# A change to a kernel

A Trainium2 kernel in raw Bass. Each change is traced through the code before it is run; then its result is given, and at the end why.

## The inputs

From the reference program:

~~~python
kernel_name = 'mk_xattn_ffn_d1_seqx_r8_200a4c'
~~~

The reference program's inputs, by name, type and shape:

~~~text
x: float32 [4, 256, 128]
ctx_1024: float32 [4, 256, 128]
L0_ffn_gate_w: float32 [128, 8]
L0_ffn_gate_b: float32 [8]
L0_ffn_w1: float32 [8, 128, 512]
L0_ffn_w3: float32 [8, 128, 512]
L0_ffn_w2: float32 [8, 512, 128]
~~~

## The kernel

This version passes the check below. Parts that the changes do not touch are left out, as marked.

~~~python
from contextlib import ExitStack
import numpy as np
import concourse.bass as bass
from concourse import mybir
P = 128
BATCH, SEQ, D = 4, 256, 128
HEADS, HEAD_DIM = 16, 8
EXPERTS, FFN, TOP_K = 8, 512, 2
EPS = 1e-5
TILES = BATCH * SEQ // P
TPB = SEQ // P
GROUPS = HEADS // 4
ROWS = 32
QK_COLS = 3 * HEAD_DIM
MAX_COL = QK_COLS + 4
VCOLS = HEAD_DIM + 1
VHIGH = 4 * VCOLS
VROWS = 2 * VHIGH
HALF = HEADS // 2
SCORE_COLS = SEQ + P
FT = FFN // P
TOKENS = BATCH * SEQ
CHUNK = 512
CHUNKS = TOKENS // CHUNK
UNITS = 2 * CHUNKS * FT
LAG = 4
def constants():
    def high(a):
        bits = np.ascontiguousarray(a, np.float32).view(np.uint32).astype(np.uint64)
        return ((bits + 0x800) & 0xFFFFF000).astype(np.uint32).view(np.float32)
    slope = np.cumprod(np.full(HEADS, 2.0 ** (-8.0 / HEADS), np.float32), dtype=np.float32)
    token = np.arange(SEQ, dtype=np.float32).reshape(TPB, P).T[:, :, None]
    q = np.zeros((P, TPB, HEADS, 8), np.float32)
    k = np.zeros((P, TPB, HEADS, 8), np.float32)
    down = (-token * slope).astype(np.float32)
    q[..., 0], q[..., 1] = high(slope), slope - high(slope)
    q[..., 2], q[..., 3] = high(down), down - high(down)
    k[..., 0] = k[..., 1] = token
    k[..., 2:6] = 1.0
    p = np.arange(P)
    fold = (p[:, None] % VHIGH == np.arange(VHIGH)) & (p[:, None] < VROWS)
    return np.concatenate([np.eye(P), np.where(p[None, :] > p[:, None], -1e30, 0.0),
                           np.where(p[:, None] > p[None, :], -1e30, 0.0),
                           q.reshape(P, -1), k.reshape(P, -1), fold], 1).astype(np.float32)
def build(nc, x, ctx_in, gate_w, gate_b, w1, w3, w2, consts, out, c_dram):
    F32, F32R, BF16 = mybir.dt.float32, mybir.dt.float32r, mybir.dt.bfloat16
    ALU, ACT, AX = mybir.AluOpType, mybir.ActivationFunctionType, mybir.AxisListType
    ds = bass.ds
    with ExitStack() as stack:
        def sb(name, shape, dt=F32):
            return stack.enter_context(nc.sbuf_tensor(name, shape, dt))
        def sem(name):
            return stack.enter_context(nc.semaphore(name))
        n_const = TPB * HEADS * 8
        cf = sb("cf", [P, 3 * P + 2 * n_const + VHIGH])
        ident = cf[:, 0:P]
        q_const = cf[:, 3 * P:3 * P + n_const].rearrange("p (n c) -> p n c", c=8)
        k_const = cf[:, 3 * P + n_const:3 * P + 2 * n_const].rearrange("p (n c) -> p n c", c=8)
        fold = cf[0:VROWS, 3 * P + 2 * n_const:]
        cb = sb("cb", [P, 3, P], BF16)
        x_in = sb("x_in", [P, TILES, D])
        k_in = sb("k_in", [P, TPB, D])
        v_in = sb("v_in", [P, TPB, D])
        gate_sb = sb("gate_sb", [P, EXPERTS])
        bias_sb = sb("bias_sb", [P, EXPERTS])
        w1_sb = sb("w1_sb", [P, EXPERTS * FFN])
        w3_sb = sb("w3_sb", [P, EXPERTS * FFN])
        w2_sb = sb("w2_sb", [P, EXPERTS * FFN])
        bn = sb("bn", [P, TILES, 6])
        stats = sb("stats", [P, TILES * 2])
        veps = sb("veps", [P, TILES])
        power = sb("power", [P, TILES])
        rstd = sb("rstd", [P, TILES])
        q_nat = sb("q_nat", [P, TPB * HEADS, ROWS])
        k_nat = sb("k_nat", [P, TPB * HEADS, ROWS])
        qk_t = sb("qk_t", [P, GROUPS, 2, SEQ], F32R)
        q_max_t = sb("q_max_t", [P, GROUPS, SEQ], F32R)
        neg_max = sb("neg_max", [P, TPB, 4])
        max_nat = sb("max_nat", [P, TPB, 4, ROWS])
        zeros = sb("zeros", [P, TPB * D])
        v_pad = sb("v_pad", [P, TPB * HEADS * VROWS + VROWS], F32R)
        probs = [sb(f"probs{i}", [P, 2, SCORE_COLS]) for i in range(2)]
        p_high = [[sb(f"p_high{i}{h}", [P, 2, SCORE_COLS], F32R) for h in range(2)]
                  for i in range(2)]
        p_low = [[sb(f"p_low{i}{h}", [P, 2, SCORE_COLS], F32R) for h in range(2)]
                 for i in range(2)]
        o_t = sb("o_t", [VROWS, GROUPS, SEQ])
        r_den = sb("r_den", [P, TPB, HALF])
        attn = sb("attn", [P, TPB, HALF, HEAD_DIM])
        x_mid = sb("x_mid", [P, TILES, D])
        x_norm = sb("x_norm", [P, TILES, D])
        xh = sb("xh", [P, TOKENS], F32R)
        xl = sb("xl", [P, TOKENS], F32R)
        gate_hl = sb("gate_hl", [P, 2, EXPERTS], F32R)
        logits = sb("logits", [P, TILES, EXPERTS])
        row = sb("row", [P, TILES])
        prob = sb("prob", [P, TILES, EXPERTS])
        top = sb("top", [P, TILES, 8])
        rest = sb("rest", [P, TILES, EXPERTS])
        comb = sb("comb", [P, EXPERTS, TILES])
        comb_t = sb("comb_t", [P, EXPERTS * TILES])
        comb_all = [sb(f"comb_all{i}", [P, TOKENS]) for i in range(2)]
        wh = [[sb(f"wh{m}_{i}", [P, FFN], F32R) for m in range(3)] for i in range(2)]
        wl = [[sb(f"wl{m}_{i}", [P, FFN], F32R) for m in range(3)] for i in range(2)]
        silu = [sb(f"silu{i}", [P, CHUNK]) for i in range(2)]
        hid = [sb(f"hid{i}", [P, CHUNK]) for i in range(2)]
        hh = [sb(f"hh{i}", [P, CHUNK], F32R) for i in range(4)]
        hl = [sb(f"hl{i}", [P, CHUNK], F32R) for i in range(4)]
        part = [sb(f"part{i}", [P, CHUNK]) for i in range(2)]
        acc = sb("acc", [P, CHUNKS, CHUNK])
        y = x_norm
        banks = stack.enter_context(nc.psum_tensor("banks", [P, 8, 512], F32))
        s1 = banks[:, 0:2]
        s2 = [banks[:, 2:4], banks[:, 4:6]]
        pv = banks[:, 6]
        misc = banks[:, 7]
        g_ps = [banks[:, 0], banks[:, 1]]
        u_ps = [banks[:, 2], banks[:, 3]]
        d_ps = [banks[:, 4], banks[:, 5]]
        k_rows = k_nat[:, :, 0:QK_COLS].rearrange("p n (r c) -> p n r c", c=HEAD_DIM)
        w_sb = (w1_sb, w3_sb, w2_sb)
        first_s1 = ((s1, banks[:, 5:7]), (banks[:, 2:4], s1), (banks[:, 5:7], s1))
        by_sums = pv[:, SEQ:SEQ + TPB * VROWS].rearrange("p (t c) -> p t c", t=TPB)
        in_misc = misc[:, 0:TPB * VROWS].rearrange("p (t c) -> p t c", t=TPB)
        def diagonal(bank):
            return bank.rearrange("p (a b) -> p a b", b=SEQ)[:, :, 0:P]
        const_in = sem("const_in")
        first_in = sem("first_in")
        k_loaded = sem("k_loaded")
        v_loaded = sem("v_loaded")
        rest_in = sem("rest_in")
        gate_in = sem("gate_in")
        w_first_in = sem("w_first_in")
        w_in = sem("w_in")
        comb_out = sem("comb_out")
        comb_in = [sem(f"comb_in{i}") for i in range(2)]
        out_sem = sem("out_sem")
        dve_chain = sem("dve_chain")
        pool_chain = sem("pool_chain")
        masks_ready = sem("masks_ready")
        var_ready = sem("var_ready")
        power_ready = sem("power_ready")
        rstd_ready = sem("rstd_ready")
        q_nat_ready = sem("q_nat_ready")
        k_nat_ready = sem("k_nat_ready")
        v_ready = [sem(f"v_ready{i}") for i in range(2)]
        stacked = sem("stacked")
        stack_kept = sem("stack_kept")
        s1_done = [sem(f"s1_done{i}") for i in range(2)]
        max_done = [sem(f"max_done{i}") for i in range(2)]
        max_split = sem("max_split")
        max_turned = sem("max_turned")
        q_max_ready = sem("q_max_ready")
        s2_done = [sem(f"s2_done{i}") for i in range(2)]
        exp_done = [sem(f"exp_done{i}") for i in range(2)]
        low_done = [sem(f"low_done{i}") for i in range(2)]
        pv_done = [sem(f"pv_done{i}") for i in range(2)]
        pv_kept = sem("pv_kept")
        pv_turned = [sem(f"pv_turned{i}") for i in range(2)]
        attn_done = [sem(f"attn_done{i}") for i in range(2)]
        x_norm_ready = sem("x_norm_ready")
        x_turned = sem("x_turned")
        xh_ready = sem("xh_ready")
        xl_ready = sem("xl_ready")
        gate_ready = sem("gate_ready")
        logits_done = sem("logits_done")
        shifted = sem("shifted")
        gate_exp = sem("gate_exp")
        logits_kept = sem("logits_kept")
        comb_turned = sem("comb_turned")
        k_high = sem("k_high")
        w_first_high = sem("w_first_high")
        w_first = sem("w_first")
        w_high = sem("w_high")
        w_split = [sem(f"w_split{i}") for i in range(2)]
        up_done = sem("up_done")
        silu_done = [sem(f"silu_done{i}") for i in range(2)]
        mul_done = [sem(f"mul_done{i}") for i in range(2)]
        hh_done = [sem(f"hh_done{i}") for i in range(4)]
        hl_done = [sem(f"hl_done{i}") for i in range(4)]
        down_done = [sem(f"down_done{i}") for i in range(4)]
        scaled = [sem(f"scaled{i}") for i in range(2)]
        summed = [sem(f"summed{i}") for i in range(2)]
        y_turned = sem("y_turned")
        y_ready = sem("y_ready")
        def after(n):
            return n + 1
        block = stack.enter_context(nc.Block())
        X_PIECES = ((0, 4), (4, 8))
        FIRST_WEIGHTS = ((0, 0), (0, 1), (0, 2), (1, 0), (1, 1))
        LAST = BATCH - 1
        PAIRS = EXPERTS // 2
        @block.sync
        def _(sp):
            tiled = lambda a: a.rearrange("(n p) d -> p n d", p=P)
            sp.dma_start(x_in[:, 0:TPB], tiled(x)[:, 0:TPB]).then_inc(first_in, 16)
            sp.dma_start(k_in[:], tiled(ctx_in)[:, 0:TPB]).then_inc(k_loaded, 16)
            sp.dma_start(v_in[:], tiled(ctx_in)[:, 0:TPB]).then_inc(v_loaded, 16)
            sp.dma_start(x_in[:, TPB:], tiled(x)[:, TPB:]).then_inc(rest_in, 16)
            sp.dma_start(gate_sb[:], gate_w).then_inc(gate_in, 16)
            sp.dma_start(bias_sb[:], gate_b.partition_broadcast(P)).then_inc(gate_in, 16)
            def load_weights(experts, signal):
                for w_sb_, w in ((w1_sb, w1), (w3_sb, w3)):
                    sp.dma_start(w_sb_[:].rearrange("p (e f) -> p e f", e=EXPERTS)[:, experts],
                                 w.rearrange("e d f -> d e f")[:, experts]).then_inc(signal, 16)
                tiles = slice(experts.start * FT, experts.stop * FT)
                sp.dma_start(w2_sb[:].rearrange("p (n d) -> p n d", d=D)[:, tiles],
                             w2.rearrange("(n p) d -> p n d", p=P)[:, tiles]).then_inc(signal, 16)
            def load_keys(b):
                sp.wait_ge(k_nat_ready, b)
                sp.dma_start(k_in[:], tiled(ctx_in)[:, ds(TPB * b, TPB)]).then_inc(k_loaded, 16)
            def load_values(b):
                sp.wait_ge(v_ready[0], b)
                sp.wait_ge(v_ready[1], b)
                sp.dma_start(v_in[:], tiled(ctx_in)[:, ds(TPB * b, TPB)]).then_inc(v_loaded, 16)
            load_weights(slice(0, 2), w_first_in)
            load_keys(1)
            load_weights(slice(2, EXPERTS), w_in)
            with sp.Fori(1, LAST) as b:
                load_values(b)
                load_keys(b + 1)
            load_values(LAST)
            sp.wait_ge(comb_turned, 1)
            for q in range(P // 32):
                sp.dma_start(c_dram[:, 32 * q:32 * q + 32].rearrange("(c i) j -> i c j", i=32),
                             comb_t[32 * q:32 * q + 32, :].rearrange("i (c j) -> i c j", j=32))\
                    .then_inc(comb_out, 16)
            sp.wait_ge(comb_out, 16 * (P // 32))
            rows = c_dram.rearrange("(e n) t -> e (n t)", e=EXPERTS)
            def load_comb(i, e):
                sp.dma_start(comb_all[i][:], rows[ds(e, 1), :].rearrange("a t -> (a t)")
                             .partition_broadcast(P)).then_inc(comb_in[i], 16)
            for i in range(2):
                load_comb(i, i)
            with sp.Fori(1, PAIRS) as pair:
                for i in range(2):
                    for c in range(CHUNKS):
                        sp.wait_ge(scaled[c], after(2 * pair + (i - 1)))
                    load_comb(i, 2 * pair + i)
            flat = tiled(out)
            half = TILES // 2
            for c in range(2):
                sp.wait_ge(y_ready, c + 1)
                sp.dma_start(flat[:, c * half:(c + 1) * half],
                             y[:, c * half:(c + 1) * half]).then_inc(out_sem, 16)
            sp.wait_ge(out_sem, 32)
        @block.tensor
        def _(pe):
            for s in (*pv_done, *pv_turned, up_done, *down_done):
                pe.sem_inc(s, 1)
            def stack_group(g, bank):
                for nat, at in ((q_nat, 0), (k_nat, SEQ)):
                    for t in range(TPB):
                        src = nat[:, t * HEADS + 4 * g:t * HEADS + 4 * g + 4, :]
                        last = nc.tensor.transpose(bank[:, at + t * P:at + (t + 1) * P],
                                                   src.rearrange("p h r -> p (h r)"), ident)
                last.then_inc(stacked, 1)
            def masked(banks_, mask):
                for j in range(2):
                    nc.tensor.matmul(diagonal(banks_[:, j]), cb[:, 0, :],
                                     mask.unsqueeze(1).broadcast_to([P, 2, P]),
                                     start=True, stop=False, skip_group_check=True)
            def rows_of(half, j):
                return slice(ROWS * (2 * half + j), ROWS * (2 * half + j + 1))
            def scores_for_maxima(g, half, s1=s1):
                masked(s1, cb[:, 1, :])
                for j in range(2):
                    q, k = qk_t[rows_of(half, j), g, 0, :], qk_t[rows_of(half, j), g, 1, :]
                    nc.tensor.matmul(s1[:, j, P:P + SEQ], q[:, P:SEQ], k[:, 0:SEQ],
                                     start=False, stop=False, skip_group_check=True)
                for j in range(2):
                    q, k = qk_t[rows_of(half, j), g, 0, :], qk_t[rows_of(half, j), g, 1, :]
                    last = nc.tensor.matmul(s1[:, j, 0:P], q[:, 0:P], k[:, 0:P],
                                            start=False, stop=True, skip_group_check=True)
                last.then_inc(s1_done[half], 1)
            def scores_for_exp(g, half):
                masked(s2[half], cb[:, 2, :])
                for j in range(2):
                    q, k = q_max_t[rows_of(half, j), g, :], qk_t[rows_of(half, j), g, 1, :]
                    nc.tensor.matmul(s2[half][:, j, 0:SEQ], k[:, 0:P], q[:, 0:SEQ],
                                     start=False, stop=False, skip_group_check=True)
                for j in range(2):
                    q, k = q_max_t[rows_of(half, j), g, :], qk_t[rows_of(half, j), g, 1, :]
                    last = nc.tensor.matmul(s2[half][:, j, SEQ:SEQ + P], k[:, P:SEQ], q[:, P:SEQ],
                                            start=False, stop=True, skip_group_check=True)
                last.then_inc(s2_done[half], 1)
            def values(g, half):
                sums = pv[0:VROWS, 0:SEQ]
                for j in range(2):
                    h = 4 * g + 2 * half + j
                    first, final = 2 * half + j == 0, 2 * half + j == 3
                    for t, cols, to in ((0, slice(0, SEQ), sums),
                                        (1, slice(SEQ, SEQ + P), sums[:, P:SEQ])):
                        own = v_pad[:, (t * HEADS + h) * VROWS:(t * HEADS + h + 1) * VROWS]
                        nc.tensor.matmul(to, own, p_high[g % 2][half][:, j, cols],
                                         start=first and t == 0, stop=False,
                                         skip_group_check=True)
                        last = nc.tensor.matmul(to, own, p_low[g % 2][half][:, j, cols],
                                                start=False, stop=final and t == 1,
                                                skip_group_check=True)
                last.then_inc(pv_done[half], 1)
            def turn_max():
                for t in range(TPB):
                    last = nc.tensor.transpose(misc[:, t * P:(t + 1) * P],
                                               max_nat[:, t].rearrange("p h r -> p (h r)"), ident)
                last.then_inc(max_turned, 1)
            def turn_values(grp, to):
                for t in range(TPB):
                    for i in range(2):
                        last = nc.tensor.matmul(to[:, t, i * VHIGH:(i + 1) * VHIGH],
                                                o_t[:, 2 * grp + i, t * P:(t + 1) * P], fold,
                                                start=True, stop=True)
                last.then_inc(pv_turned[grp], 1)
            def turn_x(tiles):
                for i, t in enumerate(tiles):
                    last = nc.tensor.transpose(misc[:, i * P:(i + 1) * P], x_norm[:, t, :], ident)
                last.then_inc(x_turned, 1)
            pe.wait_ge(const_in, 16)
            pe.wait_ge(q_nat_ready, 1)
            pe.wait_ge(k_nat_ready, 1)
            stack_group(0, misc)
            stack_group(1, banks[:, 2])
            pe.wait_ge(masks_ready, 1)
            pe.wait_ge(stack_kept, 1)
            scores_for_maxima(0, 0)
            stack_group(2, banks[:, 3])
            stack_group(3, banks[:, 4])
            scores_for_maxima(0, 1, first_s1[0][1])
            pe.wait_ge(stack_kept, 3)
            scores_for_maxima(1, 0, first_s1[1][0])
            pe.wait_ge(max_done[0], 1)
            scores_for_maxima(1, 1, first_s1[1][1])
            pe.wait_ge(max_split, 1)
            turn_max()
            pe.wait_ge(max_done[1], 1)
            scores_for_maxima(2, 0, first_s1[2][0])
            pe.wait_ge(max_done[0], 2)
            pe.wait_ge(q_max_ready, 1)
            scores_for_exp(0, 0)
            pe.wait_ge(max_done[1], 2)
            scores_for_maxima(2, 1, first_s1[2][1])
            pe.wait_ge(max_split, 2)
            turn_max()
            pe.wait_ge(max_done[0], 3)
            pe.wait_ge(stack_kept, GROUPS)
            scores_for_exp(0, 1)
            def sequence(b, last_one):
                for g in range(GROUPS):
                    n = 4 * b + g
                    more = [not last_one or g + ahead < GROUPS for ahead in range(4)]
                    if more[1]:
                        pe.wait_ge(q_max_ready, n + 2)
                        pe.wait_ge(exp_done[0], after(n + 1))
                        scores_for_exp((g + 1) % GROUPS, 0)
                    if more[1] and not more[3]:
                        pe.wait_ge(exp_done[1], after(n + 1))
                        scores_for_exp((g + 1) % GROUPS, 1)
                    if more[3]:
                        pe.wait_ge(max_done[1], n + 3)
                        pe.wait_ge(stack_kept, n + 4)
                        scores_for_maxima((g + 3) % GROUPS, 0)
                    pe.wait_ge(pv_kept, after(n))
                    if g == 0:
                        pe.wait_ge(attn_done[1], after(b))
                    if g == 2 and not last_one:
                        pe.wait_ge(attn_done[0], after(b + 1))
                    if last_one and g == 2:
                        pe.wait_ge(q_max_ready, GROUPS * BATCH)
                        turn_values(0, in_misc)
                    if g % 2 == 0:
                        pe.wait_ge(v_ready[g // 2], b + 1)
                    pe.wait_ge(low_done[0], n + 1)
                    values(g, 0)
                    if more[2]:
                        pe.wait_ge(max_split, n + 3)
                        pe.wait_ge(stack_kept, GROUPS * BATCH if last_one else n + 4)
                        turn_max()
                    if more[1] and more[3]:
                        pe.wait_ge(exp_done[1], after(n + 1))
                        scores_for_exp((g + 1) % GROUPS, 1)
                    pe.wait_ge(low_done[1], n + 1)
                    values(g, 1)
                    if more[3]:
                        pe.wait_ge(max_done[0], n + 4)
                        scores_for_maxima((g + 3) % GROUPS, 1)
                    if g % 2 and not last_one:
                        pe.wait_ge(pv_kept, after(n + 1))
                        turn_values(g // 2, by_sums)
                    if not last_one:
                        if g == 0:
                            pe.wait_ge(q_nat_ready, b + 2)
                            pe.wait_ge(k_nat_ready, b + 2)
                        pe.wait_ge(q_max_ready, n + 3)
                        stack_group(g, misc)
                    if last_one and g == 2:
                        pe.wait_ge(attn_done[0], after(b + 1))
                        pe.wait_ge(x_norm_ready, 1)
                        turn_x(range(4))
            def gate(tiles):
                for t in tiles:
                    o = pv[:, 2 * t * EXPERTS:2 * (t + 1) * EXPERTS]
                    at = slice(t * P, (t + 1) * P)
                    nc.tensor.matmul(o, xh[:, at], gate_hl[:].rearrange("p a e -> p (a e)"),
                                     start=True, stop=False, skip_group_check=True)
                    last = nc.tensor.matmul(o[:, 0:EXPERTS], xl[:, at], gate_hl[:, 0, :],
                                            start=False, stop=True, skip_group_check=True)
                return last
            def up(k, base, pair):
                i, c, j = k // (CHUNKS * FT) % 2, k // FT % CHUNKS, k % FT
                n = k % UNITS
                turn = base + k // 2
                if c == 0 and j == 0 and k:
                    pe.wait_ge(w_split[i], after(3 * (pair + k // UNITS - 1 + i) + 1))
                xs = slice(c * CHUNK, (c + 1) * CHUNK)
                js = slice(j * P, (j + 1) * P)
                for m, ps in ((0, g_ps[n % 2]), (1, u_ps[n % 2])):
                    if m == 0:
                        pe.wait_ge(silu_done[n % 2], after(turn))
                    else:
                        if c == 0 and j == 0 and k:
                            pe.wait_ge(w_split[i], after(3 * (pair + k // UNITS - 1 + i) + 2))
                        pe.wait_ge(mul_done[n % 2], after(turn))
                    nc.tensor.matmul(ps, wh[i][m][:, js], xh[:, xs], start=True, stop=False)
                    nc.tensor.matmul(ps, wh[i][m][:, js], xl[:, xs], start=False, stop=False)
                    last = nc.tensor.matmul(ps, wl[i][m][:, js], xh[:, xs], start=False, stop=True)
                last.then_inc(up_done, 1)
            def down(k, pair):
                i, c, j = k // (CHUNKS * FT), k // FT % CHUNKS, k % FT
                if j == 0:
                    pe.wait_ge(scaled[c], after(2 * pair + i))
                    if c == 0:
                        pe.wait_ge(w_split[i], after(3 * (pair + i)))
                pe.wait_ge(hl_done[k % 4], after(UNITS // 4 * pair + k // 4 + 1))
                js = slice(j * P, (j + 1) * P)
                h, l = hh[k % 4][:], hl[k % 4][:]
                nc.tensor.matmul(d_ps[c], wh[i][2][:, js], h, start=j == 0, stop=False)
                nc.tensor.matmul(d_ps[c], wh[i][2][:, js], l, start=False, stop=False)
                nc.tensor.matmul(d_ps[c], wl[i][2][:, js], h, start=False,
                                 stop=j == FT - 1).then_inc(down_done[k % 4], 1)
            def add_turned(c, src, first):
                for t in range(CHUNK // P):
                    last = nc.tensor.matmul(banks[:, 6 + c, t * P:(t + 1) * P],
                                            src[:, t * P:(t + 1) * P], ident,
                                            start=first and t == 0, stop=not first,
                                            skip_group_check=True)
                if not first:
                    last.then_inc(y_turned, 1)
            with pe.Fori(0, LAST) as b:
                sequence(b, False)
            sequence(LAST, True)
            pe.wait_ge(w_first, 2)
            pe.wait_ge(xl_ready, 1)
            pe.wait_ge(exp_done[0], after(GROUPS * BATCH))
            up(0, 0, 0)
            pe.wait_ge(pv_kept, after(GROUPS * BATCH))
            turn_values(1, in_misc)
            up(1, 0, 0)
            pe.wait_ge(gate_ready, 1)
            gate(range(4))
            up(2, 0, 0)
            pe.wait_ge(attn_done[1], after(BATCH))
            pe.wait_ge(x_norm_ready, 2)
            turn_x(range(4, 8))
            up(3, 0, 0)
            pe.wait_ge(xl_ready, 2)
            gate(range(4, 8)).then_inc(logits_done, 1)
            pe.wait_ge(w_first, len(FIRST_WEIGHTS))
            with pe.Fori(0, PAIRS - 1) as pair:
                for k in range(UNITS):
                    up(k + LAG, UNITS // 2 * pair, pair)
                    down(k, pair)
            pair = PAIRS - 1
            for k in range(UNITS):
                if k + LAG < UNITS:
                    up(k + LAG, UNITS // 2 * pair, pair)
                down(k, pair)
                if k == UNITS - 3:
                    pe.wait_ge(summed[0], after(EXPERTS - 1))
                    add_turned(0, acc[:, 0, :], True)
                if k == UNITS - 2:
                    pe.wait_ge(summed[1], after(EXPERTS - 1))
                    add_turned(1, acc[:, 1, :], True)
            for c in range(CHUNKS):
                pe.wait_ge(scaled[c], after(EXPERTS))
                add_turned(c, part[c], False)
        @block.scalar
        def _(act):
            for s in (*exp_done, pv_kept, *silu_done):
                act.sem_inc(s, 1)
            act.dma_start(cf[:], consts).then_inc(const_in, 16)
            act.wait_ge(k_loaded, 16)
            k_src = k_in[:].rearrange("p n (h c) -> p (n h) c", c=HEAD_DIM)
            nc.scalar.activation(k_rows[:, :, 2, :].bitcast(F32R), k_src, ACT.Copy)
            nc.scalar.activation(k_rows[:, :, 0, :].bitcast(F32R), k_src, ACT.Copy)
            act.wait_ge(const_in, 16)
            nc.scalar.activation(k_nat[:, :, QK_COLS:ROWS], k_const, ACT.Copy)\
                .then_inc(k_high, 1)
            def keep_stack(g, bank, count):
                act.wait_ge(stacked, count)
                nc.scalar.activation(qk_t[:, g].rearrange("p a t -> p (a t)"), bank,
                                     ACT.Copy).then_inc(stack_kept, 1)
            def exponentials(g, half, n):
                act.wait_ge(s2_done[half], n + 1)
                if not (isinstance(n, int) and n == 0):
                    act.wait_ge(low_done[half], n)
                    act.wait_ge(pv_done[half], after(n - 1))
                src = s2[half][:, :, 0:SCORE_COLS]
                nc.scalar.activation(probs[half][:], src, ACT.Exp)
                nc.scalar.activation(p_high[g % 2][half][:], src, ACT.Exp)\
                    .then_inc(exp_done[half], 1)
            for g, bank in enumerate((misc, banks[:, 2], banks[:, 3], banks[:, 4])):
                keep_stack(g, bank, g + 1)
            act.wait_ge(w_first_in, 48)
            for i, m in FIRST_WEIGHTS:
                nc.scalar.activation(wh[i][m][:], w_sb[m][:, i * FFN:(i + 1) * FFN], ACT.Copy)\
                    .then_inc(w_first_high, 1)
            for half in range(2):
                exponentials(0, half, 0)
            def keep_sums(g, b, n):
                act.wait_ge(pv_done[1], after(n + 1))
                act.wait_ge(pv_turned[g // 2], after(b))
                nc.scalar.activation(o_t[:, g, :], pv[0:VROWS, 0:SEQ], ACT.Copy)\
                    .then_inc(pv_kept, 1)
            def sequence(b, last_one):
                for g in range(GROUPS):
                    n = 4 * b + g
                    if last_one and g == GROUPS - 1:
                        keep_sums(g, b, n)
                    elif g % 2 and not last_one:
                        exponentials(g + 1, 0, n + 1)
                        keep_sums(g, b, n)
                        exponentials(g + 1, 1, n + 1)
                    else:
                        exponentials(g + 1, 0, n + 1)
                        exponentials(g + 1, 1, n + 1)
                        keep_sums(g, b, n)
                    if not last_one:
                        keep_stack(g, misc, n + GROUPS + 1)
                    if last_one and g == 2:
                        keep_x(0)
            def keep_x(piece):
                act.wait_ge(x_turned, piece + 1)
                lo, hi = X_PIECES[piece]
                nc.scalar.activation(xh[:, lo * P:hi * P], misc[:, 0:(hi - lo) * P],
                                     ACT.Copy).then_inc(xh_ready, 1)
            def silu_unit(k, pair):
                act.wait_ge(up_done, after(UNITS * pair + k + 1))
                act.wait_ge(mul_done[k % 2], after(UNITS // 2 * pair + k // 2))
                nc.scalar.activation(silu[k % 2][:], g_ps[k % 2], ACT.Silu)\
                    .then_inc(silu_done[k % 2], 1)
            def high_unit(k, pair):
                act.wait_ge(mul_done[k % 2], after(UNITS // 2 * pair + k // 2 + 1))
                act.wait_ge(down_done[k % 4], after(UNITS // 4 * pair + k // 4))
                nc.scalar.activation(hh[k % 4][:], hid[k % 2][:], ACT.Copy)\
                    .then_inc(hh_done[k % 4], 1)
            with act.Fori(0, LAST) as b:
                sequence(b, False)
            sequence(LAST, True)
            silu_unit(0, 0)
            silu_unit(1, 0)
# ... lines 561 to 581 left out
        def _(pool):
# ... lines 583 to 585 left out
            def link(ins, base=0):
                pool_steps[0] += 1
                ins.then_inc(pool_chain, 1)
                pool.wait_ge(pool_chain, base + pool_steps[0])
            def none(n):
                return zeros[:, 0:n * HEAD_DIM].rearrange("p (n c) -> p n c", c=HEAD_DIM)
            k_src = k_in[:].rearrange("p n (h c) -> p (n h) c", c=HEAD_DIM)
            def low_keys():
                nc.gpsimd.tensor_tensor(k_rows[:, :, 1, :].bitcast(F32R), k_src,
                                        k_rows[:, :, 0, :], ALU.subtract).then_inc(k_nat_ready, 1)
            def keys(b, base):
                pool.wait_ge(k_loaded, 16 * b + 16)
                nc.gpsimd.tensor_tensor(k_rows[:, :, 2, :].bitcast(F32R), k_src,
                                        none(TPB * HEADS), ALU.add)
                link(nc.gpsimd.tensor_tensor(k_rows[:, :, 0, :].bitcast(F32R), k_src,
                                             none(TPB * HEADS), ALU.add), base)
                low_keys()
            def parts(t, grp, low):
                first = (t * HEADS + grp * HALF) * VROWS + (VHIGH if low else 0)
                flat = v_pad[:, first:first + 4 * (VROWS + VCOLS)]\
                    .rearrange("p (h c) -> p h c", c=VROWS + VCOLS)[:, :, 0:VCOLS]
                flat2 = v_pad[:, first + 4 * VROWS:first + 4 * VROWS + 4 * (VROWS + VCOLS)]\
                    .rearrange("p (h c) -> p h c", c=VROWS + VCOLS)[:, :, 0:VCOLS]
                return flat, flat2
            def value_columns(b, grp, base):
                pool.wait_ge(v_loaded, 16 * b + 16)
                for low in (False, True):
                    for t in range(TPB):
                        for i, dst in enumerate(parts(t, grp, low)):
# ... lines 615 to 628 left out
            def low_probs(g, n):
                pool.wait_ge(exp_done[0], after(n + 1))
                nc.gpsimd.tensor_tensor(p_low[g % 2][0][:], probs[0][:],
                                        p_high[g % 2][0][:].bitcast(F32), ALU.subtract)\
                    .then_inc(low_done[0], 1)
            def low_first(n):
                i, m = FIRST_WEIGHTS[n]
                pool.wait_ge(w_first_high, n + 1)
                nc.gpsimd.tensor_tensor(wl[i][m][:], w_sb[m][:, i * FFN:(i + 1) * FFN],
                                        wh[i][m][:].bitcast(F32), ALU.subtract).then_inc(w_first, 1)
            def inverse_root(tiles, count):
                pool.wait_ge(var_ready, count)
                nc.gpsimd.tensor_tensor(rstd[:, tiles], veps[:, tiles], power[:, tiles], ALU.pow)\
                    .then_inc(rstd_ready, 1)
            nc.gpsimd.memset(power[:], -0.5)
            link(nc.gpsimd.memset(zeros[:], 0.0))
            nc.gpsimd.memset(v_pad[:].bitcast(F32), 0.0).then_inc(pool_chain, 1)
            pool_steps[0] += 1
            inverse_root(slice(0, TPB), 1)
            pool.wait_ge(k_high, 1)
            low_keys()
            pool.wait_ge(pool_chain, 2)
            for t in range(TPB):
                for grp in range(2):
# ... lines 653 to 661 left out
            def sequence(b, last_one, base):
                for g in range(GROUPS):
                    n = 4 * b + g
                    if not last_one and g == 0:
                        pool.wait_ge(stacked, n + GROUPS)
                        keys(b + 1, base)
                    if not (last_one and g == GROUPS - 1):
                        low_probs(g + 1, n + 1)
                    if not last_one and g % 2:
                        pool.wait_ge(pv_done[1], after(n + 1))
                        value_columns(b + 1, g // 2, base)
                    if last_one and g == 1:
                        inverse_root(slice(0, TPB * LAST), 3)
# ... lines 675 to 678 left out
            assert pool_steps[0] == before + 3
            sequence(LAST, True, 0)
            for n in range(3, len(FIRST_WEIGHTS)):
                low_first(n)
            inverse_root(slice(TPB * LAST, TILES), 4)
            def low_unit(k, pair):
                pool.wait_ge(hh_done[k % 4], UNITS // 4 * pair + k // 4 + 1)
                pool.wait_ge(down_done[k % 4], after(UNITS // 4 * pair + k // 4))
                nc.gpsimd.tensor_tensor(hl[k % 4][:], hid[k % 2][:], hh[k % 4][:].bitcast(F32),
                                        ALU.subtract).then_inc(hl_done[k % 4], 1)
            def add_chunk(c, count):
                pool.wait_ge(scaled[c], after(count))
                pool.wait_ge(summed[c], after(count - 1))
                nc.gpsimd.tensor_tensor(acc[:, c, :], acc[:, c, :], part[c][:], ALU.add)\
                    .then_inc(summed[c], 1)
            def experts(pair, last_one):
                for k in range(UNITS):
                    if not (last_one and k + LAG + 2 >= UNITS):
                        low_unit(k + LAG + 2, pair)
                    if k % FT == FT - 1 and not (last_one and k >= UNITS // 2):
                        add_chunk(k // FT % CHUNKS, 2 * pair + k // (FT * CHUNKS) + 1)
            for k in range(LAG + 2):
                low_unit(k, 0)
            with pool.Fori(0, PAIRS - 1) as pair:
                experts(pair, False)
            experts(PAIRS - 1, True)
        @block.vector
        def _(dve):
# ... lines 707 to 709 left out
            def link(ins, base=0):
                steps[0] += 1
                ins.then_inc(dve_chain, 1)
                dve.wait_ge(dve_chain, base + steps[0])
# ... lines 714 to 717 left out
            def tile_sums(src, tiles, base):
                for t in tiles:
                    last = nc.vector.bn_stats(bn[:, t, :], src[:, t, :])
                link(last, base)
            def moments(tiles, scale, base):
                for t in tiles:
                    last = nc.vector.bn_aggr(stats[:, 2 * t:2 * t + 2], bn[:, t, :])
                link(last, base)
                at = slice(tiles[0], tiles[-1] + 1)
                nc.vector.tensor_scalar(veps[:, at], var[:, at], EPS, scale, ALU.add, ALU.mult)\
                    .then_inc(var_ready, 1)
# ... lines 729 to 737 left out
            def x_normalised(tiles):
                for t in tiles:
                    last = nc.vector.tensor_scalar(x_norm[:, t, :], x_in[:, t, :],
                                                   stats[:, 2 * t:2 * t + 1], rstd[:, t:t + 1],
                                                   ALU.subtract, ALU.mult)
                link(last)
            def queries(b_next, base):
                src = x_norm[:, ds(TPB * b_next, TPB), :].rearrange("p n (h c) -> p (n h) c",
                                                                    c=HEAD_DIM)
                rows = q_nat[:, :, 0:QK_COLS].rearrange("p n (r c) -> p n r c", c=HEAD_DIM)
                link(nc.vector.tensor_copy(
                    rows[:, :, 0:2, :].bitcast(F32R),
                    src.unsqueeze(2).broadcast_to([P, TPB * HEADS, 2, HEAD_DIM])), base)
                nc.vector.tensor_tensor(rows[:, :, 2, :].bitcast(F32R), src, rows[:, :, 0, :],
                                        ALU.subtract).then_inc(q_nat_ready, 1)
            def maxima(half, count, s1=s1):
                if half == 0 and not (isinstance(count, int) and count == 1):
                    dve.wait_ge(max_split, count - 1)
                dve.wait_ge(s1_done[half], count)
                hs = slice(2 * half, 2 * half + 2)
                nc.vector.tensor_reduce(neg_max[:, 0, hs], s1[:, :, 0:P], AX.X, ALU.max,
                                        negate=True)
                return nc.vector.tensor_reduce(neg_max[:, 1, hs], s1[:, :, P:P + SEQ], AX.X,
                                               ALU.max, negate=True).then_inc(max_done[half], 1)
            def split_maxima(base, count):
                if not (isinstance(count, int) and count == 1):
                    dve.wait_ge(max_turned, count - 1)
                dve.wait_ge(max_done[0], count)
                dve.wait_ge(max_done[1], count)
                link(nc.vector.tensor_copy(max_nat[:, :, :, MAX_COL].bitcast(F32R), neg_max[:]),
                     base)
                nc.vector.tensor_tensor(max_nat[:, :, :, MAX_COL + 1].bitcast(F32R), neg_max[:],
                                        max_nat[:, :, :, MAX_COL], ALU.subtract)\
                    .then_inc(max_split, 1)
            def place_maxima(g, count):
                dve.wait_ge(max_turned, count)
                dve.wait_ge(stack_kept, count)
                nc.vector.tensor_tensor(q_max_t[:, g, :], misc[:, 0:SEQ],
                                        qk_t[:, g, 0, :].bitcast(F32), ALU.add)\
                    .then_inc(q_max_ready, 1)
            def finish_heads(b, grp, base, turned):
                dve.wait_ge(pv_turned[grp], after(b + 1))
                o = turned.rearrange("p t (h c) -> p t h c", c=VCOLS)
                link(nc.vector.reciprocal(r_den[:], o[:, :, :, HEAD_DIM]), base)
                nc.vector.tensor_tensor(
                    attn[:], o[:, :, :, 0:HEAD_DIM],
                    r_den[:].unsqueeze(3).broadcast_to([P, TPB, HALF, HEAD_DIM]), ALU.mult)\
                    .then_inc(attn_done[grp], 1)
            def add_residual(b, grp):
                dve.wait_ge(attn_done[grp], after(b + 1))
                cols = slice(grp * HALF * HEAD_DIM, (grp + 1) * HALF * HEAD_DIM)
                return nc.vector.tensor_tensor(
                    x_mid[:, ds(TPB * b, TPB), cols], attn[:].rearrange("p t h c -> p t (h c)"),
                    x_in[:, ds(TPB * b, TPB), cols], ALU.add)
            def low_probs(g, n):
                dve.wait_ge(exp_done[1], after(n + 1))
                nc.vector.tensor_tensor(p_low[g % 2][1][:], probs[1][:],
                                        p_high[g % 2][1][:].bitcast(F32), ALU.subtract)\
                    .then_inc(low_done[1], 1)
# ... lines 797 to 808 left out
            x_normalised(range(TPB, TILES))
            def x_mid_normalised(tiles, count):
                dve.wait_ge(rstd_ready, count)
                for t in tiles:
                    last = nc.vector.tensor_scalar(x_norm[:, t, :], x_mid[:, t, :],
                                                   stats[:, 2 * t:2 * t + 1], rstd[:, t:t + 1],
                                                   ALU.subtract, ALU.mult)
                    if t in (3, 7):
                        last.then_inc(x_norm_ready, 1)
            def low_x(piece):
                dve.wait_ge(xh_ready, piece + 1)
                lo, hi = X_PIECES[piece]
                nc.vector.tensor_tensor(xl[:, lo * P:hi * P], misc[:, 0:(hi - lo) * P],
                                        xh[:, lo * P:hi * P].bitcast(F32),
                                        ALU.subtract).then_inc(xl_ready, 1)
            def keep_logits():
                dve.wait_ge(logits_done, 1)
                sums = pv[:, 0:2 * TILES * EXPERTS].rearrange("p (t a e) -> p t a e", t=TILES, a=2)
                link(nc.vector.tensor_tensor(
                    logits[:], sums[:, :, 1],
                    bias_sb[:].unsqueeze(1).broadcast_to([P, TILES, EXPERTS]), ALU.add), base)
                nc.vector.tensor_tensor(logits[:], logits[:], sums[:, :, 0], ALU.add)\
                    .then_inc(logits_kept, 1)
            def sequence(b, last_one, per):
                base = per * b
                for g in range(GROUPS):
                    n = 4 * b + g
                    more = [not last_one or g + ahead < GROUPS for ahead in range(4)]
                    if not last_one and g == 0:
                        dve.wait_ge(stacked, 4 * b + GROUPS)
                    low_probs(g, n)
                    if last_one and g == 2:
                        x_mid_normalised(range(4), 3)
                    if last_one and g == 3:
                        low_x(0)
                        x_mid_normalised(range(4, TPB * LAST), 3)
                    if more[3]:
                        maxima(0, n + 4)
                    if more[2]:
                        place_maxima((g + 2) % GROUPS, n + 3)
                    if not last_one and g == 0:
                        queries(b + 1, base)
                    if last_one and g == 0:
                        dve.wait_ge(q_max_ready, n + 3)
                        tile_sums(x_mid, range(3), base)
                    if more[3]:
                        maxima(1, n + 4)
                        split_maxima(base, n + 4)
                    if not last_one and g % 2:
                        finish_heads(b, g // 2, base, by_sums)
                        last = add_residual(b, g // 2)
                    if last_one and g >= 2:
                        finish_heads(b, g - 2, base, in_misc)
                        last = add_residual(b, g - 2)
                    if last_one and g == 1:
                        tile_sums(x_mid, range(3, TPB * LAST), base)
                        moments(range(TPB * LAST), 1.0, base)
                        dve.wait_ge(gate_in, 32)
                        link(nc.vector.tensor_copy(gate_hl[:, 0, :], gate_sb[:]), base)
                        nc.vector.tensor_tensor(gate_hl[:, 1, :], gate_sb[:],
                                                gate_hl[:, 0, :].bitcast(F32),
                                                ALU.subtract).then_inc(gate_ready, 1)
                return last
            def multiply(k, pair):
                dve.wait_ge(silu_done[k % 2], after(UNITS // 2 * pair + k // 2 + 1))
                dve.wait_ge(hl_done[(k - 2) % 4],
                            after(UNITS // 4 * pair + (k - 2) // 4 + 1))
                nc.vector.tensor_tensor(hid[k % 2][:], silu[k % 2][:], u_ps[k % 2], ALU.mult)\
                    .then_inc(mul_done[k % 2], 1)
            before = steps[0]
            PER = 7
# ... lines 880 to 884 left out
            base = PER * LAST
            link(sequence(LAST, True, PER), base)
            tile_sums(x_mid, range(TPB * LAST, TILES), base)
            moments(range(TPB * LAST, TILES), 1.0, base)
# ... lines 889 to 895 left out
            dve.wait_ge(logits_kept, 1)
            def split_weights(i, m, e, count):
                src = w_sb[m][:, ds(e * FFN, FFN)]
                ins = nc.vector.tensor_copy(wh[i][m][:], src)
                ins.then_inc(w_high, 1)
                dve.wait_ge(w_high, count)
                nc.vector.tensor_tensor(wl[i][m][:], src, wh[i][m][:].bitcast(F32),
                                        ALU.subtract).then_inc(w_split[i], 1)
# ... lines 904 to 929 left out
            def scale(k, pair):
                i, c = k // (CHUNKS * FT), k // FT % CHUNKS
                dve.wait_ge(down_done[k % 4], after(UNITS // 4 * pair + k // 4 + 1))
                dve.wait_ge(comb_in[i], 16 * (pair + 1))
                dve.wait_ge(summed[c], after(2 * pair + i))
                nc.vector.tensor_tensor(part[c][:], d_ps[c],
                                        comb_all[i][:, c * CHUNK:(c + 1) * CHUNK], ALU.mult)\
                    .then_inc(scaled[c], 1)
            def experts(pair, last_one):
                count = 6 * pair
                for k in range(UNITS):
                    if not (last_one and k + LAG + 2 >= UNITS):
                        multiply(k + LAG + 2, pair)
                    if k == 1:
                        dve.wait_ge(down_done[3], after(UNITS // 4 * pair))
                        split_weights(1, 2, 2 * pair + 1, count + 1)
                    if not last_one and k in (5, 6):
                        dve.wait_ge(up_done, after(UNITS * pair + UNITS // 2))
                        split_weights(0, k - 5, 2 * pair + 2, count + k - 3)
                    if not last_one and k == 9:
                        dve.wait_ge(down_done[3], after(UNITS // 4 * pair + UNITS // 8))
                        split_weights(0, 2, 2 * pair + 2, count + 4)
                    if not last_one and k in (12, 13):
                        dve.wait_ge(up_done, after(UNITS * pair + UNITS))
                        split_weights(1, k - 12, 2 * pair + 3, count + k - 7)
                    if k % FT == FT - 1:
                        scale(k, pair)
            dve.wait_ge(w_first_in, 48)
            dve.wait_ge(w_in, 48)
            with dve.Fori(0, PAIRS - 1) as pair:
                experts(pair, False)
            experts(PAIRS - 1, True)
            half = TILES // 2
            for c in range(CHUNKS):
                dve.wait_ge(y_turned, c + 1)
                nc.vector.tensor_tensor(
                    y[:, c * half:(c + 1) * half, :].rearrange("p t d -> p (t d)"),
                    banks[:, 6 + c, :],
                    x_mid[:, c * half:(c + 1) * half, :].rearrange("p t d -> p (t d)"),
                    ALU.add).then_inc(y_ready, 1)
_INS = ["x", "ctx_1024", "L0_ffn_gate_w", "L0_ffn_gate_b", "L0_ffn_w1", "L0_ffn_w3", "L0_ffn_w2"]
def kernel(**inputs):
# ... lines 972 to 979 left out
    args = [nc.dram_tensor(name, a.shape, mybir.dt.from_np(a.dtype), kind="ExternalInput").ap()
            for name, a in arrays.items()]
    out = nc.dram_tensor("out", (TOKENS, D), mybir.dt.float32, kind="ExternalOutput").ap()
    c_dram = nc.dram_tensor("c_dram", (EXPERTS * TILES, P), mybir.dt.float32, kind="Internal").ap()
# ... lines 984 to 987 left out
~~~

## The check

Each version is built for the chip and then run in the instruction-level simulator with its race detector on. The run must end, and the outputs must be finite and agree with the reference within bounds. A version can fail by a data race, a semaphore race, a deadlock, NaN or inf, wrong values, a read of memory that it has not written, or a refusal by the build. The simulator fills memory that was never written with NaN and refuses most reads of bytes that still belong to an earlier tile.

## Change 1, to the kernel above

~~~diff
--- before.py
+++ after.py
@@ -139,7 +139,6 @@
         pool_chain = sem("pool_chain")
         masks_ready = sem("masks_ready")
         var_ready = sem("var_ready")
-        power_ready = sem("power_ready")
         rstd_ready = sem("rstd_ready")
         q_nat_ready = sem("q_nat_ready")
         k_nat_ready = sem("k_nat_ready")
@@ -315,6 +314,13 @@
                 for i, t in enumerate(tiles):
                     last = nc.tensor.transpose(misc[:, i * P:(i + 1) * P], x_norm[:, t, :], ident)
                 last.then_inc(x_turned, 1)
+            def keep_clock(count):
+                for _ in range(count):
+                    nc.tensor.matmul(banks[:, 0, SCORE_COLS:], zeros_b, zeros_b,
+                                     start=True, stop=True, skip_group_check=True)
+            zeros_b = zeros[:, 0:P // 2].bitcast(BF16)
+            pe.wait_ge(pool_chain, 1)
+            keep_clock(1)
             pe.wait_ge(const_in, 16)
             pe.wait_ge(q_nat_ready, 1)
             pe.wait_ge(k_nat_ready, 1)
@@ -330,17 +336,21 @@
             scores_for_maxima(1, 0, first_s1[1][0])
             pe.wait_ge(max_done[0], 1)
             scores_for_maxima(1, 1, first_s1[1][1])
+            keep_clock(8)
             pe.wait_ge(max_split, 1)
             turn_max()
             pe.wait_ge(max_done[1], 1)
             scores_for_maxima(2, 0, first_s1[2][0])
+            keep_clock(6)
             pe.wait_ge(max_done[0], 2)
             pe.wait_ge(q_max_ready, 1)
             scores_for_exp(0, 0)
+            keep_clock(4)
             pe.wait_ge(max_done[1], 2)
             scores_for_maxima(2, 1, first_s1[2][1])
             pe.wait_ge(max_split, 2)
             turn_max()
+            keep_clock(8)
             pe.wait_ge(max_done[0], 3)
             pe.wait_ge(stack_kept, GROUPS)
             scores_for_exp(0, 1)
~~~

### Trace

1. Hunks in order.
 - Hunk 1 deletes the semaphore name `power_ready`.
 - Hunk 2 adds `keep_clock(count)` on PE: `count` matmuls into `banks[:, 0, SCORE_COLS:]`, both operands `zeros_b`. It also adds `pe.wait_ge(pool_chain, 1)` and `keep_clock(1)` before the first stack.
 - Hunk 3 adds `keep_clock(8)` after maxima scores (1,1), 6 after (2,0), 4 after `scores_for_exp(0, 0)`, and 8 after the second `turn_max()`. All touch bank 0.

2. Is `power_ready` still used? No printed line waits on it or increments it. `inverse_root` waits on `var_ready`, and `power` is written by Pool's own memset. Several stretches are left out and decide nothing here. No printed fault.

3. Are the operands legal? `SCORE_COLS` = 256 + 128 = 384, so the output is columns 384..511: 128 fp32 on 128 partitions, inside one 2 KiB bank. `zeros` is `[P, 256]` fp32. `zeros[:, 0:64]` bitcast to BF16 is `[P, 128]`, a fitting stationary and moving operand. The output is fp32 from TensorE. The shapes agree.

4. Who writes `zeros` before PE reads it? `link(nc.gpsimd.memset(zeros[:], 0.0))` increments `pool_chain` on completion, to 1. Pool then waits for that 1 before the `v_pad` memset, which raises it to 2. Only the `zeros` memset can bring the value to 1. No printed line rewrites `zeros`, so later reads see finite zeros. This also closes the question of a semaphore race, and PE waiting on Pool makes no cycle because the `zeros` memset waits for nothing printed from PE.

5. Does `start=True` destroy a score? It clears the written bits over bank 0 but not the data. The first `keep_clock(1)` precedes `scores_for_maxima(0, 0)`, whose `masked` starts again. The 8 after (1,1) follow that group's last matmul. The 6, the 4 and the last 8 also sit between complete groups. The next use of bank 0 begins with `masked(..., start=True)`. Scores reach only column 383, so their bytes stay intact. Values close.

6. Who else uses bank 0 meanwhile? `first_s1[1][1]` is `s1` = banks 0 and 1. Group (1,1) ends with `last.then_inc(s1_done[half], 1)`, raising `s1_done[1]` to 2. DVE's `maxima` waits `dve.wait_ge(s1_done[half], count)` and then reads `s1[:, :, 0:P]` and `s1[:, :, P:P + SEQ]`, including bank 0 on all partitions. The early calls are in left-out lines, but the scores in `s1` can only be consumed by such reads, signalled by `max_done[1]` reaching 2.

7. Does anything order `keep_clock(8)` against that read? PE's last wait before it is `pe.wait_ge(max_done[0], 1)`, which covers the older (0,0) maxima in `s1`. Between the (1,1) matmuls and the eight new ones there is no wait. The signal that DVE's `maxima` waits for, `s1_done[1]`, comes from the matmul immediately in front. PE writes bank 0, columns 384..511, with no wait of its own for DVE's read of bank 0, columns 0..383; whether DVE first waits for something later of PE's lies in left-out lines.

8. Do disjoint columns rescue it? The Trainium skill's PSUM page says two engines on one bank and 32-partition quadrant at once collide even at disjoint columns; the guard must be by bank and quadrant. Both accesses cover all four quadrants. The existing code has waits of this kind: `values` at g = 2 waits `attn_done[0]` although it writes `pv` columns 0..255 and DVE reads `by_sums` from column 256.

9. Remaining places. The 6 follow `pe.wait_ge(max_done[1], 1)`, which covers (0,1) in banks 5 and 6, not (1,1); but `pe.wait_ge(max_split, 1)` says nothing of count 2 either, so the bank 0 read is still open. The 4 follow `max_done[0] >= 2`, covering (1,0); again (1,1) is unguarded. `max_done[1] >= 2` comes only after them. The last 8 follow `scores_for_maxima(2, 1, first_s1[2][1])`, again in `s1`; the wait between is `max_split >= 2`, and that split concerns the second maxima, not the third. DVE's third half-1 read of bank 0 is therefore unordered too.

10. Can the opening `keep_clock(1)` collide? Nothing printed touches bank 0 before `s1_done[0]` reaches 1, and PE's matmuls complete in program order. It closes.

11. Weighing: numbers, operands, initialisation and progress hold. The fault is the unordered PE write against DVE's read of bank 0, as with the 6 of step 9. No semaphore separates the 6 from that read on any schedule. The forecast is a PSUM bank conflict reported as a data race; the remaining doubt is whether the detector judges by bank or by bytes.

Verdict before the run: it fails with a data race (chance of passing: 13 in 100).

### Result

The version failed with a data race.

~~~text
PsumBankConflict: PSUM bank conflict (core 0): DVE READ(banks) and the earlier PE WRITE(banks) both use PSUM bank 0, partitions 0-31, and nothing orders them: the earlier instruction is PE instruction #63 and engine DVE is only synchronized with PE instructions through #51.
Prior Instruction I-216 :  PE Matmult out=[dt.float32@banks_set+384:[[4096, 128], [1, 128]]] in=[dt.bfloat16@zeros_set:[[512, 128], [1, 128]], dt.bfloat16@zeros_set:[[512, 128], [1, 128]]] start_tensor_calc=True stop_tensor_calc=True tile_size=(128, 128) tile_position=(0, 0) 
Current Instruction I-1973 : DVE TensorReduce wait:S[s1_done1]>=2 out=[dt.float32@neg_max_set+2:[[8, 128], [1, 2]]] in=[dt.float32@banks_set:[[4096, 128], [512, 2], [1, 128]]] op=AluOpType.max axis=AxisListType.X negate=True 
~~~

## Trying a fix

Step 9 found this: DVE's `TensorReduce` waiting `s1_done1` >= 2 reads bank 0, ordered only through PE #51, while PE #63, writing `banks` from offset 384, is a later `keep_clock` matmul. All four in-sequence calls get a bank whose readers have finished.

~~~diff
--- before.py
+++ after.py
@@ -317,5 +317,5 @@
             def keep_clock(count):
                 for _ in range(count):
-                    nc.tensor.matmul(banks[:, 0, SCORE_COLS:], zeros_b, zeros_b,
+                    nc.tensor.matmul(banks[:, 4, SCORE_COLS:], zeros_b, zeros_b,
                                      start=True, stop=True, skip_group_check=True)
             zeros_b = zeros[:, 0:P // 2].bitcast(BF16)
@@ -337,4 +337,5 @@
             pe.wait_ge(max_done[0], 1)
             scores_for_maxima(1, 1, first_s1[1][1])
+            pe.wait_ge(stack_kept, GROUPS)
             keep_clock(8)
             pe.wait_ge(max_split, 1)
~~~

Bank 4 holds only `stack_group(3)`, whose ACT read ends by `stack_kept` 4, until `scores_for_exp(0, 1)`, which follows every `keep_clock`. The maxima use banks 0 to 3, 5 and 6. The earlier wait cannot deadlock: all four stacks are issued before it and ACT keeps them without needing maxima. The later `masked` restarts bank 4. Left-out lines and a fault hidden behind the first one remain the risk, and it is small. Chance of passing: 91 in 100.

The patched version passed the check.

The run confirms that bank 4, with `stack_kept` awaited first, clears the reported conflict; the patched version was not run on a chip. The patch cures the fault and keeps all five calls with their counts. PE now waits for ACT's fourth `keep_stack` before the first `keep_clock(8)`. The later `pe.wait_ge(stack_kept, GROUPS)` orders nothing more. No run tested either hunk alone.

## Why change 1 failed

By the Trainium skill's PSUM page, accesses by two engines to one bank and quadrant need ordering even at disjoint columns. Before the change, `pe.wait_ge(max_done[1], 2)` stood between the (1,1) scores and PE's next write to bank 0, in (2,1). On a chip, an actual overlap would raise `PSUM_COLLISION`, and the colliding read would mostly return wrong data.

The trace in hindsight. Steps 6, 8 and 9 decided it: a read behind `s1_done[1]` at 2, no wait for that read before the 6, collision by bank. The result settles step 11's doubt: the detector judges by bank.

Step 10 is false in "Nothing printed touches bank 0 before `s1_done[0]` reaches 1": PE's own `masked` and score matmuls of (0,0) write banks 0 and 1 before that increment. Its conclusion survives, since that is one engine in order.

Step 9 calls the 4 "unguarded", yet they also follow `pe.wait_ge(q_max_ready, 1)`; whether DVE's (1,1) read precedes that signal lies in left-out lines. Its last-8 hazard, against the (2,1) read of `s1`, is real in print; the patched version has neither, as the clock matmuls left bank 0.

To carry over. When filler matmuls are inserted into a PSUM bank, list each other engine's reads and writes of that bank in the quadrants that the filler writes, and find what orders each of them before or after the filler; unused columns of the bank give no protection.
